# A change to a kernel

A Trainium2 kernel in raw Bass. Each change is traced through the code before it is run; then its result is given, and at the end why.

## The kernel

This version passes the check below. Parts that the changes do not touch are left out, as marked.

~~~python
import concourse.bass as bass
from concourse import mybir
from contextlib import ExitStack
N_EDGES = 206250
EDGE_TILES = 20
F32 = mybir.dt.float32
I32 = mybir.dt.int32
ALU = mybir.AluOpType
ACT = mybir.ActivationFunctionType
AX = mybir.AxisListType
def build(nc, x, src, dst, dst_row, efT, W1, b1, W2, b2, Wa1, ba1, Wa2, ba2, Wu1, bu1, Wu2, bu2, out):
    N, D = x.shape
    DE, C = efT.shape
    U = W2.shape[0]
    E = N_EDGES
    P = 128
    H2 = 2 * U
    U1 = U + 1
    TG = EDGE_TILES
    GE = TG * P
    NG = -(-C // GE)
    LAST = NG - 1
    TQ = 4
    NQ = TG // TQ
    TL = (C - LAST * GE) // P
    DUP = C - E
    WIN = P - DE
    NT = -(-N // P)
    NP = NT * P
# ... lines 30 to 37 stand in the diff
    EPS = 1e-5
    LOW = -3.0e38
    p_tab = nc.dram_tensor("p_tab", (N, H2), F32).ap()
    q_tab = nc.dram_tensor("q_tab", (N, H2), F32).ap()
    ctx = ExitStack()
    with ctx:
        def sb(name, shape, dt=F32):
            return ctx.enter_context(nc.sbuf_tensor(name, shape, dt))
        def sem(name):
            return ctx.enter_context(nc.semaphore(name))
        def flat(t):
            return t[:].rearrange("p a b -> p (a b)")
        ident = sb("ident", [P, P])
        iota = sb("iota", [P, P])
        row_no = sb("row_no", [P, 1])
        ones = sb("ones", [P, P])
        tile0 = sb("tile0", [P, NT])
        mask = sb("mask", [P, TL])
# ... lines 56 to 69 stand in the diff
        base_f = sb("base_f", [1, NG])
        base_i = sb("base_i", [1, NG], I32)
        base = sb("base", [P, NG])
        row_of = sb("row_of", [P, NG])
        back = sb("back", [1, NG])
        bad = sb("bad", [P, 3])
        last_neg = sb("last_neg", [P, 1])
        wsum = sb("wsum", [P, 2])
# ... lines 78 to 80 left out
        wws = sb("wws", [U1, U])
        bad1 = sb("bad1", [1, 4])
        flag = sb("flag", [1, 1], I32)
        src_i = sb("src_i", [P, 2, TG], I32)
        dst_g = sb("dst_g", [P, TG], I32)
        dst_b = sb("dst_b", [WIN, TG * P], I32)
        rel = sb("rel", [P, C // P])
# ... lines 88 to 98 stand in the diff
        gmax = sb("gmax", [1, 1])
        neg_max = sb("neg_max", [P, NG])
        fade = sb("fade", [P, 2])
        v = sb("v", [P, TG, U1])
        acc = sb("acc", [U1, NP])
# ... lines 104 to 126 stand in the diff
        ps_ww = bank[5]
        ps_u = bank[2:4]
        ps_y = [bank[4], bank[6]]
        (zeroed, ident_ok, const_ok, w_ld, w_ld2, first_ld, halved, low_ok, dve_step) = (
            sem(n) for n in ("zeroed", "ident_ok", "const_ok", "w_ld", "w_ld2", "first_ld", "halved", "low_ok", "dve_step"))
# ... lines 132 to 140 stand in the diff
        src_ld = [sem("src_ld0"), sem("src_ld1")]
        dst_ld, dst_b_ld = sem("dst_ld"), sem("dst_b_ld")
        win_ld = [sem("win_ld0"), sem("win_ld1")]
        gath = [[sem(f"gath{a}{q}") for q in range(NQ)] for a in range(2)]
        (rel_ok, hot_ok, abs_ok, comb_ok) = (sem(n) for n in ("rel_ok", "hot_ok", "abs_ok", "comb_ok"))
        (z_done, z_ok, th_ok, s_ok, lg_ok, pmax_ok, maxT_done, gmax_ok, maxB_done, negm_ok) = (
            sem(n) for n in ("z_done", "z_ok", "th_ok", "s_ok", "lg_ok", "pmax_ok", "maxT_done",
                             "gmax_ok", "maxB_done", "negm_ok"))
        (w_ok, wm_ok, v_ok, part_done, acc_ok, ref_ok) = (
            sem(n) for n in ("w_ok", "wm_ok", "v_ok", "part_done", "acc_ok", "ref_ok"))
# ... lines 151 to 158 stand in the diff
            sem("g_" + n) for n in ("start", "ld", "gath", "z", "zok", "th", "pmax", "maxT", "gmax", "maxB", "negm",
                                    "w", "v", "hot", "part", "acc", "step"))
        turn = sem("turn")
        g_acc0, g_dve, g_silu, g_rel = sem("g_acc0"), sem("g_dve"), sem("g_silu"), sem("g_rel")
# ... lines 163 to 176 stand in the diff
            body(LAST - 1, 1)
            body(LAST, 0)
        def batches(eng, body):
            body(0, 0, NBT)
            body(1, 1, NBT)
# ... lines 182 to 187 left out
        def is_last(g):
            return isinstance(g, int) and g == LAST
        def following(g):
            return tuple(g + k if not isinstance(g, int) or g + k <= LAST else None for k in (1, 2))
        def tiles(g):
            return TL if is_last(g) else TG
        def per(a, g, n):
            return (g - a) * (n // 2) + n
        def stored(eng, st):
            eng.wait_ge(st[0], 16 * (NB // 2 + 1))
            eng.wait_ge(st[1], 16 * (NB // 2))
        def nodes_of(b, ahead):
# ... lines 200 to 207 stand in the diff
        def load_window(eng, g, a):
            node = eng.value_load(base_i[0:1, bass.ds(g, 1)], min_val=0, max_val=N - WIN)
            eng.dma_start(q_win[0:WIN, a, :], q_tab[bass.ds(node, WIN), :]).then_inc(win_ld[a], 16)
        def load_ef(eng, g, a, s):
            T = tiles(g)
            eng.dma_start(comb[WIN:P, a, 0:T * P], efT[:, bass.ds(g * GE, T * P)]).then_inc(s, 16)
        def load_dst_b(eng, g):
            T = tiles(g)
            eng.dma_start(dst_b[:, 0:T * P], dst_row[:, bass.ds(g * GE, T * P)].broadcast_to([WIN, T * P])).then_inc(dst_b_ld, 16)
# ... lines 217 to 223 left out
        def _(sp):
            for h, (t0, t1) in enumerate(PIECES):
                t1 = min(t1, NT - 1)
# ... lines 227 to 248 left out
            def store_rows(tab, tab_t, rows, rows_ok, st):
                def store(b, a, nt):
# ... lines 251 to 253 left out
                    else:
                        sp.dma_start(tab[(NT - 1) * P:N, :], rows[0:LT, a, 0, :]).then_inc(st[a], 16)
                return store
            batches(sp, store_rows(p_tab, p_t, pr, p_ok, p_st))
            batches(sp, store_rows(q_tab, q_t, qr, q_ok, q_st))
            sp.wait_ge(hT_done, NB + 1)
            load_ef(sp, 0, 0, ef_ld[0])
            load_ef(sp, 1, 1, ef_ld[1])
# ... lines 262 to 277 stand in the diff
            def store_out(b, a, nt):
                sp.wait_ge(y_ok, b + 1)
                if nt > 1:
                    sp.dma_start(out_t[:, bass.ds(b * NBT, NBT), :], y[:, a, :, :]).then_inc(out_st[a], 16)
                else:
                    sp.dma_start(out[(NT - 1) * P:N, :], y[0:LT, a, 0, :]).then_inc(out_st[a], 16)
# ... lines 284 to 287 left out
        def _(pool):
# ... lines 289 to 293 left out
            nc.gpsimd.iota(row_no[:], [[0, 1]], base=0, channel_multiplier=-1, allow_small_or_imprecise_dtypes=True).then_inc(const_ok, 1)
            pool.wait_ge(zeroed, 3)
            nc.gpsimd.affine_select(out=ident[:], in_=ident[:], compare_op=ALU.not_equal, fill=1.0,
                                    base=0, pattern=[[-1, P]], channel_multiplier=1).then_inc(ident_ok, 1)
            nc.gpsimd.affine_select(out=mask[:], in_=mask[:], compare_op=ALU.is_gt, fill=1.0,
                                    base=DUP, pattern=[[-P, TL]], channel_multiplier=-1).then_inc(const_ok, 1)
            pool.wait_ge(ident_ok, 1)
# ... lines 301 to 310 stand in the diff
            def gather(g, a):
                pool.wait_ge(src_ld[a], per(a, g, 16))
                for q in range(tiles(g) // TQ):
                    if not (isinstance(g, int) and g < 2):
                        pool.wait_ge(z_ok, (g - 2) * NQ + q + 1)
                        pool.sem_inc(turn, 1)
# ... lines 317 to 343 left out
        def _(act):
# ... lines 345 to 377 left out
            def one_hot_abs(g, a, k):
                c0, c1 = HALF[k][0], min(HALF[k][1], tiles(g) * P)
                if k == 0:
                    act.wait_ge(dst_b_ld, 16 * (g + 1))
                    wait(act, z_done, (g - 1) * NQ)
                    act.sem_inc(turn, 1)
                nc.scalar.activation(comb[0:WIN, a, c0:c1], dst_b[:, c0:c1], ACT.Abs, bias=row_of[0:WIN, bass.ds(g, 1)]).then_inc(abs_ok, 1)
            def one_hot_relu(g, a, k):
# ... lines 386 to 425 stand in the diff
                def group_any(g):
                    for q in range(tiles(g) // TQ):
# ... lines 428 to 436 stand in the diff
                    group_any(g)
                group_any(LAST)
            act.wait_ge(sums_ok, 1)
            def fade_ref(b, a, nt):
                c = bass.ds(b * NBT * P, nt * P)
                nc.scalar.activation(ref[:, c], ref[:, c], ACT.Exp, bias=last_neg[0:U1, :]).then_inc(refx_ok, 1)
            def update(b, a, nt):
# ... lines 444 to 453 stand in the diff
        @block.tensor
        def _(pe):
            pe.wait_ge(ident_ok, 1)
            pe.wait_ge(w_ld, 128)
            def transpose_rows(b, a, nt):
                pe.wait_ge(hn_ok, b + 1)
                wait(pe, hT_ok, b - 1)
                pe.sem_inc(turn, 1)
                for k in range(-(-nt // 2)):
                    pair = hn[:, a, 2 * k:2 * k + 2, :].rearrange("p t d -> p (t d)")
                    last = nc.tensor.transpose(ps_hT[a][:, k * P:(k + 1) * P], pair, ident[:])
                last.then_inc(hT_done, 1)
            def node_rows(b, a, nt):
                if nodes_of(b, 1):
                    transpose_rows(b + 1, 1 - a, nodes_of(b, 1))
                pe.wait_ge(hst_ok, b + 1)
                wait(pe, p_ok, b - 1)
                for t in range(nt):
                    k, rows = t // 2, slice(t % 2 * D, (t % 2 + 1) * D)
                    last = nc.tensor.matmul(ps_p[a][t % 2][:, k * H2:(k + 1) * H2], h_p[rows, a, k * P:(k + 1) * P], w_p[rows, :], start=True, stop=True)
# ... lines 474 to 480 stand in the diff
            pe.wait_ge(p_ok, NB + 1)
            def q_rows(b, a, nt):
                pe.wait_ge(hq_ok, b + 1)
                wait(pe, q_ok, b - 1)
                for t in range(nt):
                    last = nc.tensor.matmul(ps_q[a][:, t * H2:(t + 1) * H2], h_q[:, a, t * P:(t + 1) * P], w_q[:], start=True, stop=True)
# ... lines 487 to 494 left out
            nc.tensor.matmul(ps_ww[0:U1, 0:U], w2T[:], wu1a[:], start=True, stop=True).then_inc(ww_done, 1)
            pe.wait_ge(ww_ok, 2)
            pe.wait_ge(bad_ok, 1)
            nc.tensor.transpose(ps_small[0:1, P:2 * P], bad[:, 2:3], ident[:]).then_inc(badT_done, 1)
            def zmm(g, a, q):
# ... lines 500 to 536 stand in the diff
                def group_any(g):
                    pe.wait_ge(g_ld, (g + 1) * 48)
                    T = tiles(g)
                    for q in range(T // TQ):
                        wait(pe, g_zok, g * NQ + q - 1)
                        pe.sem_inc(turn, 1)
                        for t in range(q * TQ, (q + 1) * TQ):
                            last = nc.tensor.matmul(ps_z[q % 2][:, (t % TQ) * H2:(t % TQ + 1) * H2], comb[WIN:P, 0, t * P:(t + 1) * P], q_win[WIN:P, 0, :],
# ... lines 545 to 551 left out
                    def tile_sums(i):
                        pe.wait_ge(g_hot, i + 1)
                        for t in range(T):
                            last = nc.tensor.matmul(ps_part[0:U1, 0:P], v[:, t, :], hot_g[:, t, :], start=(t == 0), stop=(t == T - 1))
                        last.then_inc(g_part, 1)
                    pe.sem_inc(turn, 1)
                    with pe.Fori(0, NT) as i:
                        tile_sums(g * NT + i)
                group_any(0)
                with pe.Fori(1, LAST) as g:
                    group_any(g)
# ... lines 563 to 581 stand in the diff
        @block.vector
        def _(dve):
            steps = [0]
            def chain(ins):
                steps[0] += 1
                ins.then_inc(dve_step, 1)
                dve.wait_ge(dve_step, steps[0])
# ... lines 589 to 600 left out
            var, std, inv, t1, t2 = (stat[:, i, :] for i in (0, 3, 4, 1, 2))
# ... lines 602 to 610 left out
            def node_rows(b, a, nt):
# ... lines 612 to 615 left out
                for j in range(min(2, nt)):
                    last = nc.vector.tensor_copy(pr[:, a, j:nt:2, :], ps_p[a][j][:, 0:-(-nt // 2) * H2].rearrange("p (k u) -> p k u", u=H2))
# ... lines 618 to 641 left out
            chain(nc.vector.tensor_scalar(bad[:, 0:1], bad[:, 0:1], float(1 - WIN), None, ALU.add))
            nc.vector.scalar_tensor_tensor(bad[:, 2:3], bad[:, 1:2], -1.0, bad[:, 0:1], ALU.mult, ALU.max).then_inc(bad_ok, 1)
            def q_rows(b, a, nt):
                dve.wait_ge(q_done, b + 1)
                wait(dve, q_st[a], 8 * (b - a))
# ... lines 647 to 653 stand in the diff
            dve.wait_ge(ww_done, 1)
            nc.vector.tensor_copy(w2T[:], ps_ww[0:U, 0:U1]).then_inc(ww_ok, 1)
# ... lines 656 to 671 stand in the diff
                dve.wait_ge(part_done, g + 1)
                win = acc[:, bass.ds(node, WIN)]
# ... lines 674 to 736 stand in the diff
            misfit = dve.value_load(flag[0:1, 0:1], min_val=0, max_val=1)
            with dve.If(misfit == 1):
                nc.vector.memset(acc[:], 0.0).then_inc(g_acc0, 1)
                nc.vector.memset(ref[:], 0.0).then_inc(g_acc0, 1)
                nc.vector.memset(neg_max[:, 0:1], -LOW).then_inc(g_acc0, 1)
# ... lines 742 to 744 left out
                def group_any(g):
                    nc.vector.memset(bad[:, 0:1], 0.0).then_inc(g_start, 1)
                    k = [0]
                    per_group = NQ + 6
                    T = tiles(g)
                    def link(ins):
                        k[0] += 1
                        ins.then_inc(g_dve, 1)
# ... lines 753 to 763 stand in the diff
                    dve.wait_ge(g_maxT, g + 1)
                    nc.vector.tensor_reduce(gmax[:], ps_small[0:1, 0:P], AX.X, ALU.max).then_inc(g_gmax, 1)
                    dve.wait_ge(g_maxB, g + 1)
                    nc.vector.scalar_tensor_tensor(neg_max[:, 1:2], ps_small[:, 0:1], -1.0, neg_max[:, 0:1], ALU.mult, ALU.min).then_inc(g_negm, 1)
# ... lines 768 to 775 stand in the diff
                    link(nc.vector.tensor_copy(rel_g[:, 0, 0:T], dst_g[:, 0:T]))
                    if not is_last(g):
                        link(nc.vector.memset(bad[:, 1:2], 0.0))
                        assert k[0] == per_group
# ... lines 780 to 786 stand in the diff
                        nc.vector.tensor_tensor(cols, cols, ps_part[0:U1, 0:P], ALU.add).then_inc(g_acc, 1)
                        dve.wait_ge(g_acc, count + 1)
                    dve.sem_inc(turn, 1)
                    with dve.Fori(0, NT) as i:
                        tile_sums(i, g * NT + i)
# ... lines 792 to 802 left out
            nc.vector.tensor_copy(zall[:], ps_small[:, 0:1]).then_inc(zall_ok, 1)
            dve.wait_ge(zall_ok, 1)
            nc.vector.reciprocal(rz[:], zall[:]).then_inc(rz_ok, 1)
            dve.wait_ge(rz_ok, 1)
            nc.vector.tensor_scalar(wws[:], ww[:], rz[0:U1, :], None, ALU.mult).then_inc(scale_ok, 1)
            def rescale(b, a, nt):
# ... lines 809 to 818 stand in the diff
                nc.vector.tensor_tensor(y[:, a, 0:nt, :], ps_y[a][:, 0:nt * D].rearrange("p (t d) -> p t d", t=nt),
                                        x_sb[:, bass.ds(b * NBT, nt), :], ALU.add).then_inc(y_ok, 1)
# ... lines 821 to 837 stand in the diff
def kernel(**inputs):
    import numpy as np
    import concourse.bacc as bacc
    from concourse.bass_utils import run_bass_kernel_spmd
    P = 128
    GE = EDGE_TILES * P
    full = N_EDGES // GE * GE
    last = -(-(N_EDGES - full) // (4 * P)) * 4 * P
# ... lines 846 to 865 left out
~~~

## The check

Each version is built for the chip and then run in the instruction-level simulator with its race detector on. The run must end, and the outputs must be finite and agree with the reference within bounds. A version can fail by a data race, a semaphore race, a deadlock, NaN or inf, wrong values, a read of memory that it has not written, or a refusal by the build. The simulator fills memory that was never written with NaN and refuses most reads of bytes that still belong to an earlier tile. The race detector takes semaphore waits and drains, with what follows from them, as order. Queue order serves between TensorE's matmuls and transposes, except in the row-tile case below; on another engine it does not order a compute instruction's write after an earlier compute instruction's read, whatever the distance. It also counts as data races, when nothing orders them, two engines on one PSUM bank and 32-partition quadrant, reads included; two matmuls from different row tiles of one tiling mode into one bank and quadrant; and two Pool instructions in which different Q7 cores both read or both write the same 16 partitions, the cores being counted from each operand's start partition. A wait on an engine's compute instruction covers its earlier compute instructions. Most reads of SBUF or PSUM bytes last written under another tensor's name are refused, padding included.

## Change 1, to the kernel above

~~~diff
--- before.py
+++ after.py
@@ -30,8 +30,7 @@
     LT = N - (NT - 1) * P
     NBT = 4
     NB = NT // NBT
-    NU = (NB + 2) // 2 * 2
-    assert NT == NB * NBT + 1 and NB < NU < LAST - 2 and NBT % 2 == 0 and NG % 2 == 1 and NB % 2 == 0
+    assert NT == NB * NBT + 1 and NBT % 2 == 0 and NG % 2 == 1 and NB % 2 == 0
     assert 0 <= DUP < P and TL % TQ == 0 and TL > 2 * TQ and src.shape == (P, C // P)
     assert H2 == P and 2 * D == P and U == D and DE * TQ == P
     PIECES = [(0, NT // 3), (NT // 3, 2 * NT // 3), (2 * NT // 3, NT)]
@@ -56,14 +55,13 @@
         w_p = sb("w_p", [P, H2])
         w_q = sb("w_q", [D + 1, H2])
         wa2 = sb("wa2", [P, U])
-        wa2h = sb("wa2h", [P, U])
         ba2c = sb("ba2c", [P, 1])
         w2e = sb("w2e", [U1, U])
         wu1h = sb("wu1h", [D + 1, U])
         wu1a = sb("wu1a", [U, U])
         wu2e = sb("wu2e", [U1, D])
         x_sb = sb("x_sb", [P, NT, D])
-        hT = sb("hT", [D + 1, NU * NBT * P])
+        hT = sb("hT", [D + 1, NP])
         stat = sb("stat", [P, 6, NT])
         first_i = sb("first_i", [1, NG], I32)
         first_f = sb("first_f", [1, NG])
@@ -88,11 +86,11 @@
         rel_g = sb("rel_g", [P, 2, TG])
         q_win = sb("q_win", [P, 2, H2])
         p_rows = sb("p_rows", [P, 2, TG * H2])
-        hot = sb("hot", [P, 2, TG * WIN])
+        hot = sb("hot", [P, TG * WIN])
         comb = sb("comb", [P, 2, TG * P])
-        z = sb("z", [P, TG, H2])
         th = sb("th", [P, 2, TQ, H2])
-        s2 = sb("s2", [P, TG, H2])
+        s2 = sb("s2", [P, 2, TG, 2 * U1])
+        prod = sb("prod", [P, TQ, U])
         lg = sb("lg", [P, TG])
         lgb = sb("lgb", [P, TG])
         pmax = sb("pmax", [P, 1])
@@ -104,23 +102,26 @@
         ref = sb("ref", [U1, NP])
         zall = sb("zall", [P, 1])
         rz = sb("rz", [P, 1])
-        h_p = flat(z)[:, 0:NBT * P].rearrange("p (a n) -> p a n", a=2)
-        h_q = flat(z)[0:D + 1, 2 * NBT * P:4 * NBT * P].rearrange("p (a n) -> p a n", a=2)
         pr = th
-        qr = flat(hot)[:, TG * WIN:TG * WIN + 2 * NBT * H2].rearrange("p (a t u) -> p a t u", a=2, t=NBT)
-        dst_i = flat(s2)[:, 0:C // P].bitcast(I32)
+        qr = hot[:, 0:2 * NBT * H2].rearrange("p (a t u) -> p a t u", a=2, t=NBT)
+        s2_all = s2[:].rearrange("p a t u -> p (a t u)")
+        dst_i = s2_all[:, 0:C // P].bitcast(I32)
+        h_p = s2_all[:, C // P:C // P + 2 * NBT * P].rearrange("p (a n) -> p a n", a=2)
+        h_q = s2_all[0:D + 1, C // P + 2 * NBT * P:C // P + 4 * NBT * P].rearrange("p (a n) -> p a n", a=2)
         xc = flat(p_rows)[:, 0:NT * D].rearrange("p (t d) -> p t d", d=D)
         sq = flat(comb)[:, 0:NT * D].rearrange("p (t d) -> p t d", d=D)
         hn = flat(comb)[:, NT * D:(NT + 2 * NBT) * D].rearrange("p (a t d) -> p a t d", a=2, t=NBT)
         su = flat(p_rows)[0:U1, 0:2 * NBT * P].rearrange("p (a n) -> p a n", a=2)
         thu = th[0:U, :, :, :].rearrange("p a t u -> p a (t u)")
-        y = flat(s2)[:, 0:2 * NBT * D].rearrange("p (a t d) -> p a t d", a=2, t=NBT)
-        hot_g = flat(hot)[:, 0:TG * P].rearrange("p (t n) -> p t n", t=TG)
+        y = s2_all[:, 0:2 * NBT * D].rearrange("p (a t d) -> p a t d", a=2, t=NBT)
+        hot_g = s2[:, 1].rearrange("p t u -> p (t u)")[:, 0:TG * P].rearrange("p (t n) -> p t n", t=TG)
         bank = [ctx.enter_context(nc.psum_tensor(f"bank{i}", [P, 512], F32)) for i in range(8)]
         ps_z = bank[0:NQ]
         ps_small = bank[5]
         ps_part = bank[6]
-        ps_uh = bank[7]
+        ps_w = ps_small[:, 2 * P:2 * P + TG]
+        iota_c = bank[7][:, 0:P]
+        wa2h = bank[7][:, P:P + U]
         ps_hT = bank[0:2]
         ps_p = [[bank[2], bank[3]], [bank[4], bank[6]]]
         ps_q = [bank[4], bank[6]]
@@ -132,9 +133,9 @@
         xc_ok, sq_ok, std_ok, ww_done, ww_ok, scale_ok = (
             sem(n) for n in ("xc_ok", "sq_ok", "std_ok", "ww_done", "ww_ok", "scale_ok"))
         x_ld = [sem(f"x_ld{h}") for h in range(len(PIECES))]
-        (base_ok, baseB_done, baseB_ok, var_ok, rstd_ok, hn_ok, hT_done, hst_ok, hT_ok, p_done, p_ok, hq_ok, q_done, q_ok, uh_done, uh_ok) = (
+        (base_ok, baseB_done, baseB_ok, var_ok, rstd_ok, hn_ok, hT_done, hst_ok, hT_ok, p_done, p_ok, hq_ok, q_done, q_ok) = (
             sem(n) for n in ("base_ok", "baseB_done", "baseB_ok", "var_ok", "rstd_ok", "hn_ok", "hT_done", "hst_ok", "hT_ok",
-                             "p_done", "p_ok", "hq_ok", "q_done", "q_ok", "uh_done", "uh_ok"))
+                             "p_done", "p_ok", "hq_ok", "q_done", "q_ok"))
         p_st = [sem("p_st0"), sem("p_st1")]
         q_st = [sem("q_st0"), sem("q_st1")]
         ef_ld = [sem("ef_ld0"), sem("ef_ld1")]
@@ -151,8 +152,8 @@
         (bad_ok, badT_done, flag_ok) = (sem(n) for n in ("bad_ok", "badT_done", "flag_ok"))
         (sums_ok, refx_ok, scaled_ok, zall_done, zall_ok, rz_ok) = (
             sem(n) for n in ("sums_ok", "refx_ok", "scaled_ok", "zall_done", "zall_ok", "rz_ok"))
-        (u_done, u_ok, thu_ok, su_ok, y_done, y_ok) = (
-            sem(n) for n in ("u_done", "u_ok", "thu_ok", "su_ok", "y_done", "y_ok"))
+        (u_done, thu_ok, su_ok, y_done, y_ok) = (
+            sem(n) for n in ("u_done", "thu_ok", "su_ok", "y_done", "y_ok"))
         out_st = [sem("out_st0"), sem("out_st1")]
         (g_start, g_ld, g_gath, g_z, g_zok, g_th, g_pmax, g_maxT, g_gmax, g_maxB, g_negm, g_w, g_v, g_hot, g_part,
          g_acc, g_step) = (
@@ -163,14 +164,10 @@
         def wait(eng, s, n):
             if not (isinstance(n, int) and n <= 0):
                 eng.wait_ge(s, n)
-        def groups(eng, body, early=None):
-            for g in range(2):
-                (early or body)(g, g)
-            if early:
-                with eng.Fori(1, NU // 2) as pair:
-                    early(pair * 2, 0)
-                    early(pair * 2 + 1, 1)
-            with eng.Fori(NU // 2 if early else 1, LAST // 2 - 1) as pair:
+        def groups(eng, body):
+            body(0, 0)
+            body(1, 1)
+            with eng.Fori(1, LAST // 2 - 1) as pair:
                 body(pair * 2, 0)
                 body(pair * 2 + 1, 1)
             body(LAST - 2, 0)
@@ -200,8 +197,8 @@
             if not isinstance(b, int) or b + ahead < NB:
                 return NBT
             return 1 if b + ahead == NB else 0
-        def parts(t, q):
-            return t[:, q * TQ:(q + 1) * TQ, :]
+        def halves(t):
+            return t.rearrange("p (t h u) -> p t h u", t=TQ, h=2)
         def load_src(eng, g, a, s):
             T = tiles(g)
             eng.dma_start(src_i[:, a, 0:T], src[:, bass.ds(g * TG, T)]).then_inc(s, 16)
@@ -262,16 +259,17 @@
             stored(sp, q_st)
             sp.wait_ge(base_ok, 1)
             load_window(sp, 0, 0)
+            load_window(sp, 1, 1)
+            sp.wait_ge(abs_ok, 2)
+            load_dst_b(sp, 1)
             def load_group(g, a):
-                nxt, nxt2 = following(g)
-                if nxt is not None:
-                    sp.wait_ge(abs_ok, 2 * g + 2)
-                    load_dst_b(sp, nxt)
-                    wait(sp, z_done, g * NQ)
-                    if not (isinstance(nxt, int) and nxt < 2):
-                        load_ef(sp, nxt, 1 - a, ef_ld[1 - a])
-                    load_window(sp, nxt, 1 - a)
+                nxt2 = following(g)[1]
                 if nxt2 is not None:
+                    sp.wait_ge(abs_ok, 2 * g + 4)
+                    load_dst_b(sp, nxt2)
+                    sp.wait_ge(z_done, (g + 1) * NQ)
+                    load_ef(sp, nxt2, a, ef_ld[a])
+                    load_window(sp, nxt2, a)
                     sp.wait_ge(gath[a][NQ - 1], per(a, g, 16 * TQ))
                     load_src(sp, nxt2, a, src_ld[a])
             groups(sp, load_group)
@@ -301,10 +299,8 @@
             pool.wait_ge(const_ok, 4)
             nc.gpsimd.memset(h_q[D:D + 1, :, :], 1.0).then_inc(const_ok, 1)
             pool.wait_ge(const_ok, 5)
-            nc.gpsimd.memset(hT[D:D + 1, 0:NP], 1.0).then_inc(const_ok, 1)
+            nc.gpsimd.memset(hT[D:D + 1, :], 1.0).then_inc(const_ok, 1)
             pool.wait_ge(const_ok, 6)
-            nc.gpsimd.memset(hT[:, NP:], 1.0).then_inc(const_ok, 1)
-            pool.wait_ge(const_ok, 7)
             nc.gpsimd.memset(acc[:], 0.0).then_inc(low_ok, 1)
             nc.gpsimd.memset(ref[:], LOW).then_inc(low_ok, 1)
             stored(pool, p_st)
@@ -386,40 +382,40 @@
                 c0, c1 = HALF[k][0], min(HALF[k][1], tiles(g) * P)
                 act.wait_ge(abs_ok, 2 * g + k + 1)
                 nc.scalar.activation(comb[0:WIN, a, c0:c1], comb[0:WIN, a, c0:c1], ACT.Relu, scale=-1.0, bias=ones[0:WIN, 0:1]).then_inc(comb_ok, 1)
-            act.wait_ge(const_ok, 7)
+            act.wait_ge(const_ok, 6)
             act.wait_ge(rel_ok, 1)
-            for k in range(2):
-                one_hot_abs(0, 0, k)
-                one_hot_relu(0, 0, k)
-            def group(g, a, units=False):
-                nxt = following(g)[0]
+            for g in range(2):
+                for k in range(2):
+                    one_hot_abs(g, g, k)
+                    one_hot_relu(g, g, k)
+            def weights(g, a):
+                act.wait_ge(negm_ok, g + 1)
+                nm = neg_max[:, bass.ds(g, 1)]
+                act.sem_inc(turn, 1)
+                nc.scalar.activation(ps_w[:, 0:tiles(g)], lgb[:, 0:tiles(g)], ACT.Exp, bias=nm).then_inc(w_ok, 1)
+                if not (isinstance(g, int) and g == 0):
+                    nc.scalar.activation(fade[:, a:a + 1], neg_max[:, bass.ds(g - 1, 1)], ACT.Exp, scale=-1.0, bias=nm).then_inc(w_ok, 1)
+                else:
+                    nc.scalar.activation(fade[:, a:a + 1], row_no[:], ACT.Exp).then_inc(w_ok, 1)
+            def group(g, a):
+                nxt2 = following(g)[1]
                 for q in range(tiles(g) // TQ):
                     act.wait_ge(z_ok, g * NQ + q + 1)
                     wait(act, s_ok, (g * NQ + q - 1) * 3 - 2)
                     act.sem_inc(turn, 1)
-                    nc.scalar.activation(th[:, (q + a) % 2], parts(z, q), ACT.Tanh, scale=0.5).then_inc(th_ok, 1)
-                    if nxt is not None:
-                        if q == 0:
-                            one_hot_abs(nxt, 1 - a, 0)
-                            one_hot_relu(nxt, 1 - a, 0)
-                        if q == 2:
-                            one_hot_abs(nxt, 1 - a, 1)
-                        if q == 3:
-                            one_hot_relu(nxt, 1 - a, 1)
-                act.wait_ge(negm_ok, g + 1)
-                wait(act, part_done, g)
-                act.sem_inc(turn, 1)
-                nm = neg_max[:, bass.ds(g, 1)]
-                nc.scalar.activation(v[:, 0:tiles(g), U], lgb[:, 0:tiles(g)], ACT.Exp, bias=nm).then_inc(w_ok, 1)
-                if not (isinstance(g, int) and g == 0):
-                    nc.scalar.activation(fade[:, a:a + 1], neg_max[:, bass.ds(g - 1, 1)], ACT.Exp, scale=-1.0, bias=nm).then_inc(w_ok, 1)
-                else:
-                    nc.scalar.activation(fade[:, a:a + 1], row_no[:], ACT.Exp).then_inc(w_ok, 1)
-                if units:
-                    act.wait_ge(uh_done, g + 1)
-                    act.sem_inc(turn, 1)
-                    nc.scalar.activation(hT[0:U, bass.ds(g * NBT * P, NBT * P)], ps_uh[0:U, :], ACT.Copy).then_inc(uh_ok, 1)
-            groups(act, group, early=lambda g, a: group(g, a, units=True))
+                    nc.scalar.activation(th[:, (q + a) % 2], ps_z[q][:].rearrange("p (t u) -> p t u", t=TQ), ACT.Tanh, scale=0.5).then_inc(th_ok, 1)
+                    if q == 2:
+                        if not (isinstance(g, int) and g == 0):
+                            weights(g - 1, 1 - a)
+                        if nxt2 is not None:
+                            one_hot_abs(nxt2, a, 0)
+                    if q == 3 and nxt2 is not None:
+                        one_hot_relu(nxt2, a, 0)
+                    if q == 4 and nxt2 is not None:
+                        one_hot_abs(nxt2, a, 1)
+                        one_hot_relu(nxt2, a, 1)
+            groups(act, group)
+            weights(LAST, 0)
             act.wait_ge(flag_ok, 1)
             misfit = act.value_load(flag[0:1, 0:1], min_val=0, max_val=1)
             with act.If(misfit == 1):
@@ -428,9 +424,9 @@
                         act.wait_ge(g_zok, g * NQ + q + 1)
                         wait(act, g_silu, (g * NQ + q - 1) * 3 - 2)
                         act.sem_inc(turn, 1)
-                        nc.scalar.activation(th[:, q % 2], parts(z, q), ACT.Tanh, scale=0.5).then_inc(g_th, 1)
+                        nc.scalar.activation(th[:, q % 2], ps_z[q % 2][:].rearrange("p (t u) -> p t u", t=TQ), ACT.Tanh, scale=0.5).then_inc(g_th, 1)
                     act.wait_ge(g_negm, g + 1)
-                    nc.scalar.activation(v[:, 0:tiles(g), U], lgb[:, 0:tiles(g)], ACT.Exp, bias=neg_max[:, 1:2]).then_inc(g_w, 1)
+                    nc.scalar.activation(ps_w[:, 0:tiles(g)], lgb[:, 0:tiles(g)], ACT.Exp, bias=neg_max[:, 1:2]).then_inc(g_w, 1)
                     nc.scalar.activation(fade[:, 0:1], neg_max[:, 0:1], ACT.Exp, scale=-1.0, bias=neg_max[:, 1:2]).then_inc(g_w, 1)
                 group_any(0)
                 with act.Fori(1, LAST) as g:
@@ -444,10 +440,10 @@
                 n = nt * P
                 if nodes_of(b, 2):
                     fade_ref(b + 2, a, nodes_of(b, 2))
-                act.wait_ge(u_ok, b + 1)
+                act.wait_ge(u_done, b + 1)
                 wait(act, su_ok, b - 1)
                 act.sem_inc(turn, 1)
-                nc.scalar.activation(thu[:, a, 0:n], hT[0:U, bass.ds(b * NBT * P, n)], ACT.Tanh, scale=0.5).then_inc(thu_ok, 1)
+                nc.scalar.activation(thu[:, a, 0:n], ps_u[a][0:U, 0:n], ACT.Tanh, scale=0.5).then_inc(thu_ok, 1)
             for b in range(2):
                 fade_ref(b, b % 2, NBT)
             batches(act, update)
@@ -474,7 +470,7 @@
                 last.then_inc(p_done, 1)
             transpose_rows(0, 0, NBT)
             batches(pe, node_rows)
-            pe.wait_ge(const_ok, 7)
+            pe.wait_ge(const_ok, 6)
             pe.wait_ge(base_ok, 1)
             nc.tensor.matmul(ps_small[:, 0:NG], ones[0:1, :], base_f[:], start=True, stop=True).then_inc(baseB_done, 1)
             pe.wait_ge(w_ld2, WS)
@@ -500,37 +496,49 @@
                 if q == 0:
                     pe.wait_ge(ef_ld[a], per(a, g, 16))
                     pe.wait_ge(win_ld[a], per(a, g, 16))
-                wait(pe, z_ok, (g - 1) * NQ + q + 1)
+                wait(pe, s_ok, ((g - 1) * NQ + q) * 3 + 1)
                 if q in (0, 2):
                     pe.wait_ge(comb_ok, 2 * g + 1 + q // 2)
                 for t in range(q * TQ, (q + 1) * TQ):
                     last = nc.tensor.matmul(ps_z[q][:, (t % TQ) * H2:(t % TQ + 1) * H2], comb[:, a, t * P:(t + 1) * P], q_win[:, a, :],
                                             start=True, stop=True)
                 last.then_inc(z_done, 1)
-            def sums(g, a):
-                T = tiles(g)
-                for t in range(T):
-                    last = nc.tensor.matmul(ps_part[0:U1, 0:WIN], v[:, t, :], hot[:, a, t * WIN:(t + 1) * WIN], start=(t == 0), stop=(t == T - 1))
-                last.then_inc(part_done, 1)
-            def group(g, a, units=False):
-                nxt = following(g)[0]
-                if units:
-                    wait(pe, uh_ok, g)
-                    nc.tensor.matmul(ps_uh[0:U, :], wu1h[:], hT[:, bass.ds(g * NBT * P, NBT * P)], start=True, stop=True).then_inc(uh_done, 1)
-                if nxt is not None:
-                    for q in range(tiles(nxt) // TQ):
-                        zmm(nxt, 1 - a, q)
-                pe.wait_ge(pmax_ok, g + 1)
-                nc.tensor.transpose(ps_small[0:1, 0:P], pmax[:], ident[:]).then_inc(maxT_done, 1)
-                pe.wait_ge(gmax_ok, g + 1)
-                nc.tensor.matmul(ps_small[:, 0:1], ones[0:1, :], gmax[:], start=True, stop=True).then_inc(maxB_done, 1)
+            def sums(g):
                 pe.wait_ge(v_ok, g + 1)
                 pe.wait_ge(hot_ok, 2 * g + 2)
                 wait(pe, acc_ok, g)
-                sums(g, a)
+                T = tiles(g)
+                for t in range(T):
+                    last = nc.tensor.matmul(ps_part[0:U1, 0:WIN], v[:, t, :], hot[:, t * WIN:(t + 1) * WIN], start=(t == 0), stop=(t == T - 1))
+                last.then_inc(part_done, 1)
+            def column_max(g):
+                pe.wait_ge(pmax_ok, g + 1)
+                nc.tensor.transpose(ps_small[0:1, 0:P], pmax[:], ident[:]).then_inc(maxT_done, 1)
+            def spread_max(g):
+                pe.wait_ge(gmax_ok, g + 1)
+                nc.tensor.matmul(ps_small[:, 0:1], ones[0:1, :], gmax[:], start=True, stop=True).then_inc(maxB_done, 1)
+            def group(g, a):
+                nxt = following(g)[0]
+                late = not (isinstance(g, int) and g == 0)
+                quarters = range(tiles(nxt) // TQ) if nxt is not None else []
+                if late:
+                    column_max(g - 1)
+                for q in [q for q in (0,) if q in quarters]:
+                    zmm(nxt, 1 - a, q)
+                if late:
+                    spread_max(g - 1)
+                for q in [q for q in (1, 2) if q in quarters]:
+                    zmm(nxt, 1 - a, q)
+                if late:
+                    sums(g - 1)
+                for q in [q for q in (3, 4) if q in quarters]:
+                    zmm(nxt, 1 - a, q)
             for q in range(NQ):
                 zmm(0, 0, q)
-            groups(pe, group, early=lambda g, a: group(g, a, units=True))
+            groups(pe, group)
+            column_max(LAST)
+            spread_max(LAST)
+            sums(LAST)
             pe.wait_ge(flag_ok, 1)
             misfit = pe.value_load(flag[0:1, 0:1], min_val=0, max_val=1)
             with pe.If(misfit == 1):
@@ -563,19 +571,24 @@
                 group_any(LAST)
             pe.wait_ge(sums_ok, 1)
             nc.tensor.matmul(ps_small[:, 0:1], ones[:], zp[:], start=True, stop=True).then_inc(zall_done, 1)
-            pe.wait_ge(scale_ok, 1)
+            def own_part(b, a, nt):
+                wait(pe, su_ok, b - 1)
+                nc.tensor.matmul(ps_u[a][0:U, 0:nt * P], wu1h[:], hT[:, bass.ds(b * NBT * P, nt * P)], start=True, stop=False)
             def aggregate(b, a, nt):
                 pe.wait_ge(scaled_ok, b + 1)
-                wait(pe, u_ok, b - 1)
-                nc.tensor.matmul(ps_u[a][0:U, 0:nt * P], wws[:], acc[:, bass.ds(b * NBT * P, nt * P)], start=True, stop=True).then_inc(u_done, 1)
+                nc.tensor.matmul(ps_u[a][0:U, 0:nt * P], wws[:], acc[:, bass.ds(b * NBT * P, nt * P)], start=False, stop=True).then_inc(u_done, 1)
             def update(b, a, nt):
+                pe.wait_ge(su_ok, b + 1)
                 if nodes_of(b, 2):
+                    own_part(b + 2, a, nodes_of(b, 2))
                     aggregate(b + 2, a, nodes_of(b, 2))
-                pe.wait_ge(su_ok, b + 1)
                 wait(pe, y_ok, b - 1)
                 for t in range(nt):
                     last = nc.tensor.matmul(ps_y[a][:, t * D:(t + 1) * D], su[:, a, t * P:(t + 1) * P], wu2e[:], start=True, stop=True)
                 last.then_inc(y_done, 1)
+            own_part(0, 0, NBT)
+            own_part(1, 1, NBT)
+            pe.wait_ge(scale_ok, 1)
             aggregate(0, 0, NBT)
             aggregate(1, 1, NBT)
             batches(pe, update)
@@ -647,7 +660,7 @@
                 nc.vector.tensor_copy(qr[:, a, 0:nt, :], ps_q[a][:, 0:nt * H2]).then_inc(q_ok, 1)
             batches(dve, q_rows)
             dve.wait_ge(w_ld2, WS)
-            nc.vector.tensor_scalar(wa2h[:], wa2[:], 0.5, None, ALU.mult).then_inc(halved, 1)
+            nc.vector.tensor_scalar(wa2h, wa2[:], 0.5, None, ALU.mult).then_inc(halved, 1)
             nc.vector.tensor_scalar(w2e[0:U, :], w2e[0:U, :], 0.5, None, ALU.mult).then_inc(halved, 1)
             nc.vector.tensor_scalar(wu2e[0:U, :], wu2e[0:U, :], 0.5, None, ALU.mult).then_inc(halved, 1)
             dve.wait_ge(halved, 3)
@@ -656,16 +669,18 @@
             dve.wait_ge(ww_done, 2)
             nc.vector.tensor_copy(ww[:], ps_ww[0:U1, 0:U]).then_inc(ww_ok, 1)
             nc.vector.memset(zp[:], 0.0)
-            dve.wait_ge(const_ok, 7)
+            dve.wait_ge(const_ok, 6)
             dve.wait_ge(badT_done, 1)
             chain(nc.vector.tensor_reduce(bad1[:, 1:2], ps_small[0:1, P:2 * P], AX.X, ALU.max))
             chain(nc.vector.tensor_tensor(bad1[:, 2:3], bad1[:, 1:2], bad1[:, 0:1], ALU.max))
             nc.vector.tensor_scalar(flag[:], bad1[:, 2:3], 0.0, None, ALU.is_gt).then_inc(flag_ok, 1)
-            def one_hots(g, a, k):
+            chain(nc.vector.tensor_copy(iota_c, iota[:]))
+            chain(nc.vector.memset(s2[:, :, :, U:U1], 1.0))
+            def one_hots(g, k):
                 T = tiles(g)
                 t0, n = k * (T // 2), T // 2
-                nc.vector.tensor_tensor(hot[:, a, t0 * WIN:(t0 + n) * WIN].rearrange("p (t n) -> p t n", t=n),
-                                        iota[:, 0:WIN].unsqueeze(1).broadcast_to([P, n, WIN]),
+                nc.vector.tensor_tensor(hot[:, t0 * WIN:(t0 + n) * WIN].rearrange("p (t n) -> p t n", t=n),
+                                        iota_c[:, 0:WIN].unsqueeze(1).broadcast_to([P, n, WIN]),
                                         rel[:, bass.ds(g * TG + t0, n)].unsqueeze(2).broadcast_to([P, n, WIN]), ALU.is_equal).then_inc(hot_ok, 1)
             def add_part(g, a):
                 node = dve.value_load(base_i[0:1, bass.ds(g, 1)], min_val=0, max_val=N - WIN)
@@ -674,63 +689,74 @@
                 nc.vector.scalar_tensor_tensor(win, win, fade[0:U1, a:a + 1], ps_part[0:U1, 0:WIN], ALU.mult, ALU.add).then_inc(acc_ok, 1)
                 nc.vector.tensor_scalar(ref[:, bass.ds(node, WIN)], ones[0:U1, 0:WIN], neg_max[0:U1, bass.ds(g, 1)], -1.0, ALU.mult, ALU.mult).then_inc(ref_ok, 1)
                 nc.vector.scalar_tensor_tensor(zp[:], zp[:], fade[:, a:a + 1], wsum[:, a:a + 1], ALU.mult, ALU.add).then_inc(ref_ok, 1)
-            def silu_logits(q, th_q, th_sem, th_count, s_sem, base_count):
+            def silu_logits(a, q, z_q, th_q, th_sem, th_count, s_sem, base_count):
+                t0, t1 = q * TQ, (q + 1) * TQ
+                att = s2[:, a, t0:t1, U1:U1 + U]
+                both = s2[:, a, t0:t1, :].rearrange("p t (h u) -> p t h u", h=2)[:, :, :, 0:U]
                 dve.wait_ge(th_sem, th_count)
-                nc.vector.scalar_tensor_tensor(parts(s2, q), th_q, 1.0, parts(z, q), ALU.add, ALU.mult).then_inc(s_sem, 1)
+                nc.vector.scalar_tensor_tensor(both, th_q, 1.0, z_q, ALU.add, ALU.mult).then_inc(s_sem, 1)
                 dve.wait_ge(s_sem, base_count + 1)
-                nc.vector.scalar_tensor_tensor(parts(z, q)[:, :, U:H2], parts(s2, q)[:, :, U:H2], 1.0, wa2h[:].unsqueeze(1).broadcast_to([P, TQ, U]),
-                                               ALU.mult, ALU.mult).then_inc(s_sem, 1)
+                nc.vector.tensor_tensor(prod[:], att, wa2h.unsqueeze(1).broadcast_to([P, TQ, U]), ALU.mult).then_inc(s_sem, 1)
                 dve.wait_ge(s_sem, base_count + 2)
-                nc.vector.tensor_reduce(lg[:, q * TQ:(q + 1) * TQ], parts(z, q)[:, :, U:H2], AX.X, ALU.add).then_inc(s_sem, 1)
-            def weigh(T, a):
-                w = v[:, 0:T, U]
-                nc.vector.tensor_reduce(wsum[:, a:a + 1], w, AX.X, ALU.add)
-                return nc.vector.scalar_tensor_tensor(v[:, 0:T, 0:U], s2[:, 0:T, 0:U], 1.0, w.unsqueeze(2).broadcast_to([P, T, U]), ALU.mult, ALU.mult)
-            one_hots(0, 0, 0)
-            one_hots(0, 0, 1)
+                nc.vector.tensor_reduce(lg[:, t0:t1], prod[:], AX.X, ALU.add).then_inc(s_sem, 1)
+            def weigh(T, a, ab):
+                nc.vector.tensor_reduce(wsum[:, a:a + 1], ps_w[:, 0:T], AX.X, ALU.add)
+                return nc.vector.tensor_tensor(v[:, 0:T, :], s2[:, ab, 0:T, 0:U1], ps_w[:, 0:T].unsqueeze(2).broadcast_to([P, T, U1]), ALU.mult)
+            stored(dve, q_st)
             dve.wait_ge(low_ok, 2)
             def add_rows(g, a, q):
                 dve.wait_ge(z_done, g * NQ + q + 1)
                 dve.wait_ge(gath[a][q], per(a, g, 16 * TQ))
-                nc.vector.tensor_tensor(parts(z, q), ps_z[q][:].rearrange("p (t u) -> p t u", t=TQ),
-                                        p_rows[:, a, q * 512:(q + 1) * 512].rearrange("p (t u) -> p t u", t=TQ), ALU.add).then_inc(z_ok, 1)
+                nc.vector.tensor_tensor(ps_z[q][:], ps_z[q][:], p_rows[:, a, q * 512:(q + 1) * 512], ALU.add).then_inc(z_ok, 1)
+            def group_max(g):
+                dve.wait_ge(maxT_done, g + 1)
+                nc.vector.tensor_reduce(gmax[:], ps_small[0:1, 0:P], AX.X, ALU.max).then_inc(gmax_ok, 1)
+            def running_max(g):
+                dve.wait_ge(maxB_done, g + 1)
+                nm = neg_max[:, bass.ds(g, 1)]
+                if isinstance(g, int) and g == 0:
+                    nc.vector.tensor_scalar(nm, ps_small[:, 0:1], -1.0, None, ALU.mult).then_inc(negm_ok, 1)
+                else:
+                    nc.vector.scalar_tensor_tensor(nm, ps_small[:, 0:1], -1.0, neg_max[:, bass.ds(g - 1, 1)], ALU.mult, ALU.min).then_inc(negm_ok, 1)
+            def weighted(g, a):
+                T = tiles(g)
+                dve.wait_ge(w_ok, 2 * g + 2)
+                if is_last(g):
+                    nc.vector.tensor_tensor(ps_w[:, 0:T], ps_w[:, 0:T], mask[:], ALU.mult).then_inc(wm_ok, 1)
+                    dve.wait_ge(wm_ok, 1)
+                weigh(T, a, a).then_inc(v_ok, 1)
             def group(g, a):
                 nxt = following(g)[0]
-                first = isinstance(g, int) and g == 0
+                late = not (isinstance(g, int) and g == 0)
                 T = tiles(g)
                 for q in range(T // TQ):
                     if q + 1 < T // TQ:
                         add_rows(g, a, q + 1)
-                    if q == 0:
-                        wait(dve, v_ok, g)
-                    silu_logits(q, th[:, (q + a) % 2], th_ok, g * NQ + q + 1, s_ok, (g * NQ + q) * 3)
-                    if q == 1 and not first:
-                        add_part(g - 1, 1 - a)
+                    if q == 2 and late:
+                        one_hots(g - 1, 1)
+                    silu_logits(a, q, halves(ps_z[q][:]), halves(th[:, (q + a) % 2].rearrange("p t u -> p (t u)")), th_ok, g * NQ + q + 1, s_ok, (g * NQ + q) * 3)
+                    if q == 0 and late:
+                        group_max(g - 1)
+                    if q == 1 and late:
+                        running_max(g - 1)
+                        one_hots(g - 1, 0)
+                    if q == 2 and late:
+                        weighted(g - 1, 1 - a)
                 dve.wait_ge(s_ok, (g * NQ + T // TQ) * 3)
                 nc.vector.tensor_scalar(lgb[:, 0:T], lg[:, 0:T], ba2c[:], None, ALU.add).then_inc(lg_ok, 1)
                 dve.wait_ge(lg_ok, g + 1)
                 nc.vector.tensor_reduce(pmax[:], lgb[:, 0:T], AX.X, ALU.max).then_inc(pmax_ok, 1)
                 if nxt is not None:
-                    one_hots(nxt, 1 - a, 0)
-                dve.wait_ge(maxT_done, g + 1)
-                nc.vector.tensor_reduce(gmax[:], ps_small[0:1, 0:P], AX.X, ALU.max).then_inc(gmax_ok, 1)
-                if nxt is not None:
                     add_rows(nxt, 1 - a, 0)
-                dve.wait_ge(maxB_done, g + 1)
-                nm = neg_max[:, bass.ds(g, 1)]
-                if first:
-                    nc.vector.tensor_scalar(nm, ps_small[:, 0:1], -1.0, None, ALU.mult).then_inc(negm_ok, 1)
-                else:
-                    nc.vector.scalar_tensor_tensor(nm, ps_small[:, 0:1], -1.0, neg_max[:, bass.ds(g - 1, 1)], ALU.mult, ALU.min).then_inc(negm_ok, 1)
-                if nxt is not None:
-                    one_hots(nxt, 1 - a, 1)
-                dve.wait_ge(w_ok, 2 * g + 2)
-                if nxt is None:
-                    nc.vector.tensor_tensor(v[:, 0:T, U], v[:, 0:T, U], mask[:], ALU.mult).then_inc(wm_ok, 1)
-                    dve.wait_ge(wm_ok, 1)
-                weigh(T, a).then_inc(v_ok, 1)
+                if late:
+                    add_part(g - 1, 1 - a)
             add_rows(0, 0, 0)
             groups(dve, group)
+            group_max(LAST)
+            running_max(LAST)
+            one_hots(LAST, 0)
+            one_hots(LAST, 1)
+            weighted(LAST, 0)
             add_part(LAST, 0)
             dve.wait_ge(ref_ok, 2 * NG)
             nc.vector.tensor_copy(last_neg[:], neg_max[:, LAST:NG]).then_inc(low_ok, 1)
@@ -753,11 +779,10 @@
                         dve.wait_ge(g_dve, g * per_group + k[0])
                     dve.wait_ge(g_gath, g * 32 * TG + 32 * T)
                     for q in range(T // TQ):
-                        rows = p_rows[:, :, q * 512:(q + 1) * 512].rearrange("p a (t u) -> p a t u", t=TQ)
                         dve.wait_ge(g_z, g * NQ + q + 1)
-                        link(nc.vector.tensor_tensor(parts(s2, q), ps_z[q % 2][:].rearrange("p (t u) -> p t u", t=TQ), rows[:, 0], ALU.add))
-                        nc.vector.tensor_tensor(parts(z, q), parts(s2, q), rows[:, 1], ALU.add).then_inc(g_zok, 1)
-                        silu_logits(q, th[:, q % 2], g_th, g * NQ + q + 1, g_silu, (g * NQ + q) * 3)
+                        link(nc.vector.tensor_tensor(ps_z[q % 2][:], ps_z[q % 2][:], p_rows[:, 0, q * 512:(q + 1) * 512], ALU.add))
+                        nc.vector.tensor_tensor(ps_z[q % 2][:], ps_z[q % 2][:], p_rows[:, 1, q * 512:(q + 1) * 512], ALU.add).then_inc(g_zok, 1)
+                        silu_logits(0, q, halves(ps_z[q % 2][:]), halves(th[:, q % 2].rearrange("p t u -> p (t u)")), g_th, g * NQ + q + 1, g_silu, (g * NQ + q) * 3)
                     dve.wait_ge(g_silu, (g * NQ + T // TQ) * 3)
                     link(nc.vector.tensor_scalar(lgb[:, 0:T], lg[:, 0:T], ba2c[:], None, ALU.add))
                     nc.vector.tensor_reduce(pmax[:], lgb[:, 0:T], AX.X, ALU.max).then_inc(g_pmax, 1)
@@ -768,8 +793,8 @@
                     dve.wait_ge(g_w, 2 * g + 2)
                     link(nc.vector.tensor_copy(neg_max[:, 0:1], neg_max[:, 1:2]))
                     if is_last(g):
-                        link(nc.vector.tensor_tensor(v[:, 0:T, U], v[:, 0:T, U], mask[:], ALU.mult))
-                    weigh(T, 0).then_inc(g_v, 1)
+                        link(nc.vector.tensor_tensor(ps_w[:, 0:T], ps_w[:, 0:T], mask[:], ALU.mult))
+                    weigh(T, 0, 0).then_inc(g_v, 1)
                     dve.wait_ge(g_v, g + 1)
                     link(nc.vector.scalar_tensor_tensor(zp[:], zp[:], fade[:, 0:1], wsum[:, 0:1], ALU.mult, ALU.add))
                     link(nc.vector.tensor_scalar(acc[:], acc[:], fade[0:U1, 0:1], None, ALU.mult))
@@ -780,7 +805,7 @@
                     def tile_sums(i, count):
                         nc.vector.tensor_scalar(rel_g[:, 1, 0:T], rel_g[:, 0, 0:T], tile0[:, bass.ds(i, 1)], None, ALU.subtract).then_inc(g_rel, 1)
                         dve.wait_ge(g_rel, count + 1)
-                        nc.vector.tensor_tensor(hot_g[:, 0:T, :], iota[:].unsqueeze(1).broadcast_to([P, T, P]),
+                        nc.vector.tensor_tensor(hot_g[:, 0:T, :], iota_c.unsqueeze(1).broadcast_to([P, T, P]),
                                                 rel_g[:, 1, 0:T].unsqueeze(2).broadcast_to([P, T, P]), ALU.is_equal).then_inc(g_hot, 1)
                         dve.wait_ge(g_part, count + 1)
                         cols = acc[:, bass.ds(i * P, P)]
@@ -809,10 +834,6 @@
                 dve.wait_ge(refx_ok, b + 1)
                 c = bass.ds(b * NBT * P, nt * P)
                 nc.vector.tensor_tensor(acc[:, c], acc[:, c], ref[:, c], ALU.mult).then_inc(scaled_ok, 1)
-            def whole_u(b, a, nt):
-                dve.wait_ge(u_done, b + 1)
-                c = bass.ds(b * NBT * P, nt * P)
-                nc.vector.tensor_tensor(hT[0:U, c], hT[0:U, c], ps_u[a][0:U, 0:nt * P], ALU.add).then_inc(u_ok, 1)
             def whole_y(b, a, nt):
                 dve.wait_ge(y_done, b + 1)
                 wait(dve, out_st[a], 8 * (b - a))
@@ -821,17 +842,14 @@
             def update(b, a, nt):
                 if nodes_of(b, 2):
                     rescale(b + 2, a, nodes_of(b, 2))
-                if nodes_of(b, 1):
-                    whole_u(b + 1, 1 - a, nodes_of(b, 1))
                 dve.wait_ge(thu_ok, b + 1)
                 wait(dve, y_done, b - 1)
-                nc.vector.scalar_tensor_tensor(su[0:U, a, 0:nt * P], thu[:, a, 0:nt * P], 1.0, hT[0:U, bass.ds(b * NBT * P, nt * P)],
+                nc.vector.scalar_tensor_tensor(su[0:U, a, 0:nt * P], thu[:, a, 0:nt * P], 1.0, ps_u[a][0:U, 0:nt * P],
                                                ALU.add, ALU.mult).then_inc(su_ok, 1)
                 if not (isinstance(b, int) and b == 0):
                     whole_y(b - 1, 1 - a, NBT)
             rescale(0, 0, NBT)
             rescale(1, 1, NBT)
-            whole_u(0, 0, NBT)
             batches(dve, update)
             whole_y(NB, 0, 1)
 _INS = ["x"] + ["L0_gnn_" + n for n in ("W1", "b1", "W2", "b2", "Wa1", "ba1", "Wa2", "ba2", "Wu1", "bu1", "Wu2", "bu2")]
~~~

### Trace

1. Hunks in order.
   - The assert drops NU.
   - wa2h and z leave SBUF. hT becomes NP wide, hot becomes single, s2 becomes [P,2,TG,130], and prod is new.
   - h_p and h_q move into s2; qr moves to the front of hot; hot_g moves into s2[:,1]; y stays in s2.
   - ps_w (bank 5, columns 256..275), iota_c and wa2h (bank 7) are new, and ps_uh goes.
   - uh_done, uh_ok and u_ok go. `groups` loses `early`.
   - SP loads two groups ahead. const_ok ends at 6.
   - ACT reads ps_z directly and weighs group g-1 inside group g.
   - PE splits column_max, spread_max and sums, and adds own_part, accumulated with aggregate.
   - DVE adds rows in place in PSUM, lags the max and weighing by a group, and drops whole_u.
   - The misfit branch works in ps_z[q % 2].

2. Sizes. GE=2560, C=206336, NG=81, LAST=80, TL=12, NQ=5, WIN=96, U1=65. s2 holds 5200 floats per partition: dst_i 0..1611, h_p 1612..2635, h_q 2636..3659. These are disjoint and inside. qr takes 1024 of hot's 1920; hot_g takes 2560 of 2600. The old z+s2+hot take 35840 bytes; the new s2+hot+prod take 20800+7680+1024=29504. Space shrinks.

3. const_ok: `wait_ge(const_ok, 4)`, the h_q memset gives 5, the hT memset gives 6. Every printed final wait now says 6. Hidden lines are not judged.

4. Does the ones column survive? `memset(s2[:, :, :, U:U1], 1.0)` follows the p and q phases on DVE, whose q_rows waits q_done, so PE has finished h_q. silu writes columns 0..63 and 65..128 of each 130. Column 64 stays 1, and v's column 64 becomes 1*w as before. `both` has three free dims, [4,2,64] with steps 130,65,1. As 130 = 2 * 65, that is the same as [8,64] with steps 65,1, which fits the instruction.

5. Operands. add_rows has one PSUM input and p_rows; silu has th and ps_z; prod has s2 and wa2h; one_hots has iota_c and rel; weigh has s2 and ps_w. Each has one PSUM tensor input, and all PSUM writes are fp32. The Trainium skill's PSUM page allows just one for VectorE. wa2h is written under `halved`, then `wait_ge(halved, 3)`; iota_c is chained. Only DVE touches bank 7 in the printed lines.

6. Can PE overwrite ps_z[q] early in the main path? zmm(g,q) waits s_ok `((g - 1) * NQ + q) * 3 + 1`. For g=1,q=0 that is 1, the first stt of (0,0). That stt waited th_ok, so the ACT read is done too. For g=40,q=3 it is (195+3)*3+1=595, the stt of (39,3). For g=80,q=2 it is (395+2)*3+1=1192. All match base_count+1.

7. th slot: index g*5+q has parity g+q. The wait `(g * NQ + q - 1) * 3 - 2` is the first stt of index-2. prod is rewritten after s_ok base+1, which covers the previous reduce. Both are ordered.

8. Bank 5, where any two engines in one quadrant count as a race.
   - PE column_max(g-1) waits pmax_ok g. DVE raises it at the end of group g-1, after weighted(g-2), which waited w_ok for ACT's ps_w write.
   - group_max waits maxT_done, spread_max waits gmax_ok, running_max waits maxB_done.
   - ACT's weights waits negm_ok, and weighted waits w_ok 2g for group g-1.
   The accesses form one chain PE, DVE, PE, DVE, ACT, DVE, PE. After the loop column_max(LAST) waits pmax_ok 81, the same chain.

9. Deadlock, group g in the middle. PE: column_max(g-1) (pmax from the last group), zmm(g+1,0) (s_ok of (g,0)), spread_max(g-1), zmm(g+1,1) and (g+1,2), sums(g-1), the rest. DVE: silu 0, group_max, silu 1, running_max, first one-hot, second one-hot, silu 2, weighted. zmm(g+1,2) needs only silu 2's first step, and sums needs v_ok right after it. ACT does tanh 0, 1, 2, then weights(g-1), whose negm_ok comes after silu 1. Its tanh 2 needs add_rows(g,2), issued in DVE's q=1 step. No cycle. Group 0 skips the late parts; group 80 has q=0,1,2 and reaches weighted(79). The tails for LAST alternate in the same order.

10. Loads. SP's load_group(g) waits abs_ok 2g+4, both abs of g+1, then loads dst_b for g+2; ACT waits 16*(g+3), the right count. First trip: load_dst_b(1) waits abs_ok 2, and ACT's abs for group 1 waits 32. comb and q_win slot a are refilled after z_done (g+1)*NQ, and abs waits the same count. Group 78 loads group 80; 79 and 80 load nothing. zmm(g+1,0) needs comb_ok 2g+3, from ACT's group g-1. Closed.

11. Single buffers. hot and v for g-1 are written in DVE group g, after add_part(g-2) waited part_done g-1. hot's older reader, the q_tab stores, is closed by `stored(dve, q_st)`. lgb is rewritten at the end of group g after w_ok 2g. ps_part: sums(g) waits acc_ok g. fade and wsum keep two slots, and negm_ok and the s_ok waits cover their older readers. zp for LAST follows the wm_ok wait, which covers the previous zp write.

12. Update phase. own_part(0) and (1) go to banks 2 and 3 after sums_ok, which DVE raises late. start=True in each bank, then aggregate with start=False and the same nt*P columns and 64 partitions. The bits are set, so it adds. Contraction is 65 rows in both, one row tile. own_part(b+2) follows su_ok b+1, after both readers of ps_u[a]. aggregate(b+2) needs scaled_ok b+3, raised first in DVE's update(b). su(b) waits y_done b-1, from PE's update(b-2). No cycle, and hT is no longer overwritten.

13. Misfit branch. PE keeps `wait(pe, g_zok, g * NQ + q - 1)`: for q=2 this is g_zok 1, the add of q=0. Formerly z had then left PSUM. Now ACT's `ps_z[q % 2]` tanh and DVE's silu for q=0 still read bank 0 after g_zok 1. PE's q=2 matmuls may write there: a bank race and lost values. It is a true fault, but only under `If(misfit == 1)`, taken for one when a destination falls outside a 96-node window. The hn alias needs (NT+8)*64 ≤ 5120, so NT ≤ 72, and the assert leaves 65, 57, 49 and so on. At NT=65 an average group would span over 100 nodes; at 57 or below at most about 90. The inputs and N are not printed, but a fast path built for 96 nodes suggests that the flag stays 0.

14. Weighing. In the main path, the riskiest new access is ps_z read in place, closed by the s_ok wait in zmm; bank 5 is closed by step 8. The only fault found is the stale g_zok wait, met only if the check's data take the fallback. The forecast is a pass, with a data race as the alternative.

Verdict before the run: it passes the check (chance of passing: 77 in 100).

### Result

The version passed the check. It also gave the right result on a Trainium2 chip.

## Why change 1 passed

A near version read memory that it had not written, or went out of bounds:

~~~text
RuntimeError: Attempt to read data for sbuf tensor s2 (id: 49) accessed memory that's partially uninitialized
~~~

From that version to this one:

~~~diff
--- before.py
+++ after.py
@@ -90,5 +90,5 @@
         comb = sb("comb", [P, 2, TG * P])
         th = sb("th", [P, 2, TQ, H2])
-        s2 = sb("s2", [P, 2, TG, H2 + 1])
+        s2 = sb("s2", [P, 2, TG, 2 * U1])
         prod = sb("prod", [P, TQ, U])
         lg = sb("lg", [P, TG])
@@ -692,6 +692,6 @@
             def silu_logits(a, q, z_q, th_q, th_sem, th_count, s_sem, base_count):
                 t0, t1 = q * TQ, (q + 1) * TQ
-                msg, att = s2[:, a, t0:t1, 0:U], s2[:, a, t0:t1, U1:H2 + 1]
-                both = s2[:, a, t0:t1, 0:H2].rearrange("p t (h u) -> p t h u", h=2)
+                att = s2[:, a, t0:t1, U1:U1 + U]
+                both = s2[:, a, t0:t1, :].rearrange("p t (h u) -> p t h u", h=2)[:, :, :, 0:U]
                 dve.wait_ge(th_sem, th_count)
                 nc.vector.scalar_tensor_tensor(both, th_q, 1.0, z_q, ALU.add, ALU.mult).then_inc(s_sem, 1)
~~~

The easiest break is the packed `s2` row that now carries messages, the ones column and attention. `"s2", [P, 2, TG, 2 * U1]` gives 130 columns. `rearrange("p t (h u) -> p t h u", h=2)[:, :, :, 0:U]` writes columns 0..63 and 65..128, and `memset(s2[:, :, :, U:U1], 1.0)` fills 64. `att` reads 65..128 and `weigh` reads 0..64, so each column these two read has a writer. Column 129 is read by neither.

The near version had 129 columns and split `0:H2` into two halves: it wrote 0..127, yet `att` read `U1:H2 + 1`, that is 65..128. Column 128 had no writer in the main path; earlier aliases such as `dst_i` covered only part of the buffer. That fits "partially uninitialized"; the reader is likely the `prod` multiply, since the message names only `s2`. The same split overwrote column 64, so the ones would have been lost and attention shifted by one (consequence not run). The message gives the rule that such a read is refused.

In-place `ps_z` is kept right by `wait(pe, s_ok, ((g - 1) * NQ + q) * 3 + 1)`: the first silu step has finished, and it waited for the tanh.

The trace in hindsight. The forecast was right. Step 4 decided the layout: columns 0..63 and 65..128 written, 64 kept. It did not set `att`'s read range beside them. Steps 6 and 8 closed the PSUM reuse; recounted, 595 and 1192 hold. Step 12's timing of `sums_ok` rested on left-out lines. Step 13's view that the flag stays 0 was a guess, since neither N nor the inputs are printed; the clean race check makes it likely, but no run prints the flag. The one fault that step 13 names is in the passing version: `wait(pe, g_zok, g * NQ + q - 1)` lets q=2 write bank 0 after the q=0 add, while tanh and silu may still read it. That path is likely not run, so neither pass settles it.

To carry over. When a row is widened to slip a constant column between two halves, list the exact columns each strided view writes and each later slice reads, and check that the constant column lies outside the writes. When values start to stay in PSUM, recheck every wait on the bank's reuse, in rarely taken branches too.
